# A change to a kernel

A Trainium2 kernel in raw Bass. Each change is traced through the code before it is run; then its result is given, and at the end why.

## The inputs

From the reference program:

~~~python
kernel_name = 'mk_vit_tower_d1_tok_img768_r4_0978e2'
~~~

The reference program's inputs, by name, type and shape:

~~~text
x: float32 [64, 3, 224, 224]
L0_tok_W: float32 [192, 768]
L0_tok_b: float32 [192]
L0_tok_class_token: float32 [1, 192]
L0_tok_pos_embed: float32 [197, 192]
L0_attn_w_qkv: float32 [192, 576]
L0_attn_w_proj: float32 [192, 192]
L0_attn_b_proj: float32 [192]
L0_ffn_router_w: float32 [8, 192]
L0_ffn_w1: float32 [8, 192, 768]
L0_ffn_b1: float32 [8, 768]
L0_ffn_w2: float32 [8, 768, 192]
L0_ffn_b2: float32 [8, 192]
~~~

## The kernel

This version passes the check below. Parts that the changes do not touch are left out, as marked.

~~~python
from contextlib import ExitStack
import numpy as np
import concourse.bass as bass
from concourse import mybir
F32 = mybir.dt.float32
F16 = mybir.dt.float16
BF16 = mybir.dt.bfloat16
U16 = mybir.dt.uint16
U32 = mybir.dt.uint32
I32 = mybir.dt.int32
ALU = mybir.AluOpType
ACT = mybir.ActivationFunctionType
AX = mybir.AxisListType
IMGS, CHANS, SIDE, NPATCH = 64, 3, 224, 14
PATCH = SIDE // NPATCH
SEQ = NPATCH * NPATCH + 1
D = 192
DIN = CHANS * PATCH * PATCH
KIN = DIN // 128
HEADS, DH = 12, 16
REACH = 6
TOKENS = IMGS * SEQ
WINDOWS, QUERIES, KEYS = 8, 30, 42
TRIO, QUADS = 3, 4
VKEYS, VCOLS = TRIO * KEYS, HEADS * (DH + 1)
SPAN = WINDOWS * QUERIES
ROWS = SPAN // 2
BLOCKS = -(-TOKENS // SPAN)
GROUPS = -(-BLOCKS // 2)
KEY_WIDTH = SPAN + 2 * REACH
H_RING, QK_RING, RING = 6, 3, 4
TAB_PARTS, TAB_ROWS = 110, 440
assert QUERIES + 2 * REACH == KEYS and TRIO * QUADS == HEADS and TAB_ROWS >= SEQ - 1 + SPAN
EXPERTS, FF = 8, 768
MF = FF // 128
WS = 64.0
EPS = 1e-5
MASKED = -1e30
CHOSEN = 2
NUMBER_AT = 2 * D
WEIGHT_AT = NUMBER_AT + 2
PAYLOAD = WEIGHT_AT + 2 * EXPERTS
BATCH = 384
PARTS = BATCH // 128
REGION = TOKENS + BATCH
SPARE = EXPERTS * REGION
BATCHES = (CHOSEN * TOKENS + EXPERTS * (BATCH - 1)) // BATCH
HEAD = (BATCHES - 2) % 4
HEAD += 4 * (HEAD < 3)
THIRD_UP, THIRD_SHIFT = 171, 9
assert PARTS == 3 and all(n * THIRD_UP >> THIRD_SHIFT == n // 3 for n in range((TOKENS + BATCH) // 128 + 1))
STEPS, COUNTS_READ = 26, 13
PART_AT = (0, 5, 11, COUNTS_READ, STEPS)
STACK = [list(range(128)), list(range(128, 192)) + list(range(64)), list(range(64, 192))]
PRODUCTS = [(0, 0, 0), (1, 1, 0), (2, 2, 0), (0, 0, 1), (1, 1, 1)]
def need(eng, sem, value):
    if not isinstance(value, int) or value > 0:
        eng.wait_ge(sem, value)
def need_apart(eng, sem, value, met):
    eng.wait_ge(*met)
    eng.wait_ge(sem, value)
def pipeline(eng, body):
    for t in range(BLOCKS + 9):
        body(t)
def runs(t, behind):
    return behind <= t < BLOCKS + behind
def tile_rows(block, n):
    return max(0, min(ROWS, TOKENS - SPAN * block - ROWS * n))
def groups(t, behind):
    return (t - behind) // 2, (t - behind) % 2 == 0 and runs(t, behind)
EARLY = 7
def expert_loaded(t):
    if 1 <= t <= EARLY:
        return t - 1
    if BLOCKS <= t < BLOCKS + EXPERTS - EARLY:
        return t - BLOCKS + EARLY
    return None
def vit_tower(nc, xt, w_embed, bias_tab, pos, w_qk, w_v, w_p, b_p, router, w1, b1, w2, b2,
              ident, band, above, numbers, token_no, fill, region_at, out):
    sorted_dram = nc.dram_tensor("sorted_scratch", (SPARE + BATCH, PAYLOAD), U16).ap()
    with ExitStack() as ctx:
        def sb(name, shape, dt):
            return ctx.enter_context(nc.sbuf_tensor(name, shape, dt))
        ident16 = sb("ident16", [128, 128], F16)
        w1s = [sb("w1_hi", [128, EXPERTS, 3, FF], F16), sb("w1_lo", [128, EXPERTS, 2, FF], F16)]
        w2s = [sb("w2_hi", [128, EXPERTS, MF, D], F16), sb("w2_lo", [128, EXPERTS, MF, D], F16)]
        b1s = sb("b1s", [128, EXPERTS, MF], F32)
        ones16 = sb("ones16", [128, 128], F16)
        batch_row = sb("batch_row", [1, BATCHES], I32)
        batch_expert = sb("batch_expert", [1, BATCHES], I32)
        attention_part(nc, xt, w_embed, bias_tab, pos, w_qk, w_v, w_p, b_p, router, w1, w2, b1, ident, band,
                       above, token_no, region_at, numbers, fill, ident16, w1s, w2s, b1s, ones16,
                       batch_row, batch_expert, sorted_dram, out)
        experts_part(nc, sorted_dram, batch_row, batch_expert, ident16, w1s, w2s, b1s, b2, out)
def attention_part(nc, xt, w_embed, bias_tab, pos, w_qk, w_v, w_p, b_p, router, w1, w2, b1, ident, band,
                   above, token_no, region_at, numbers, fill, ident16, w1s, w2s, b1s, ones16,
                   batch_row, batch_expert, sorted_dram, out):
    v_handle = nc.dram_tensor("v_scratch", (BLOCKS * SPAN + 2 * REACH, VCOLS), F32)
    v_dram = v_handle.ap()
    tab_dram = nc.dram_tensor("tab_scratch", (TAB_ROWS, D), F32).ap()
    with ExitStack() as ctx:
        def sb(name, shape, dt):
            return ctx.enter_context(nc.sbuf_tensor(name, shape, dt))
        def pb(name, shape, dt):
            return ctx.enter_context(nc.psum_tensor(name, shape, dt))
        def sem(name):
            return ctx.enter_context(nc.semaphore(name))
# ... lines 108 to 114 left out
        tab = [sb(f"tab{k}", [ROWS, 2, D], F32) for k in range(2)]
        stage1 = sb("stage1", [128, 3, FF], F32)
        stage2 = sb("stage2", [128, MF, D], F32)
        weights32, weights16 = {"wqk": stage1[:, :, 0:2 * D], "wv": stage2[:, 0:3, :], "wp": stage2[:, 3:6, :]}, {}
        weights32["wr"] = sb("wr32", [128, 3, EXPERTS], F32)[:]
        for name, cols in (("wqk", 2 * D), ("wv", D), ("wp", D), ("wr", EXPERTS)):
# ... lines 121 to 125 left out
        MAP = [1, BATCHES, EXPERTS]
# ... lines 127 to 142 left out
        flat = prob[:].rearrange("p n h c -> p (n h c)")
        late = stage1[:].rearrange("p a c -> p (a c)")
        above32 = flat[:, 0:128]
        bp32 = flat[0:64, 256:256 + D]
        table_sizes = [BATCHES * EXPERTS] * 2 + [BATCHES] * 4 + [EXPERTS] * 4 + [EXPERTS + 1, EXPERTS]
        tables = [late[0:1, sum(table_sizes[:n]):sum(table_sizes[:n + 1])] for n in range(len(table_sizes))]
        begun, passed = (a.rearrange("p (b e) -> p b e", e=EXPERTS) for a in tables[0:2])
        sums, number, base, count, ends, first = tables[2:5], tables[5], tables[6], tables[7], tables[10], tables[11]
# ... lines 151 to 183 left out
        names = ("first_in rows_in tab_set tab_out load_c zero_mem pad_set weights embedded h1_set stats1 aggr1 rstd1 normed1 hi1 lo1 turned1 xT_set qk_done "
                 "qk_hi_set qk_main qk_lo_set k_diag_set v_done v_set v_out v_in norm_done o_hi_set "
                 "max_set scored shifted exp_set prob_turned p_set "
                 "o_lo_set o_turned oT_set proj_done h2_set stats2 aggr2 rstd2 normed2 hi2 lo2 den_set "
                 "pv_done var1 var2 setup1 setup2 turned2 xT2_set routed logit_set step weighed marks_set counted staged split_hi split_lo h2_out "
                 "later_in filled end_set table_step").split()
        s = {n: sem(n) for n in names}
# ... lines 191 to 194 left out
        SENT = 16 * 2 * CHOSEN
        KDMA, VDMA = 16 * HEADS, 16 * TRIO
        def key_halves(h, block):
            chunk, at = (1, DH * h) if h < 8 else (2, 64 + DH * (h - 8))
            to = DH * (h % 8)
            return k_diag[to:to + DH, h], qk16[block % QK_RING][at:at + DH, chunk]
        def nth_load(block):
            return 16 * (block // 2 + 1)
        block = ctx.enter_context(nc.Block())
        @block.sync
        def _(sp):
# ... lines 206 to 214 left out
            def load_tab(block):
                sp.dma_start(tab[block % 2][:], tab_dram[SPAN * block % SEQ:SPAN * block % SEQ + SPAN, :].rearrange("(n p) c -> p n c", n=2))\
                  .then_inc(s_tab[block % 2], 16)
            def load_band(block):
                sp.dma_start(band16[block % 2][:].rearrange("p n c -> p (n c)"), band[block]).then_inc(s_band[block % 2], 16)
# ... lines 220 to 227 left out
            sp.dma_start(v_dram[0:REACH, :], v_diag[0:REACH, 0, :]).then_inc(s["pad_set"], 16)
            sp.dma_start(v_dram[REACH + BLOCKS * SPAN:, :], v_diag[0:REACH, 0, :]).then_inc(s["pad_set"], 16)
            def body(t):
                g, a = t - 2, t - 4
                if runs(t, 4):
                    sp.wait_ge(s["qk_lo_set"], min(a + 2, BLOCKS))
                    need(sp, s["scored"], 2 * a)
                    for h in range(8):
                        sp.dma_start(*key_halves(h, a)).then_inc(s["k_diag_set"], 16)
                if runs(t, 3):
                    load_band(t - 3)
                if runs(t, 0) and t > 0:
                    need(sp, s["embedded"], t - 1)
                    sp.dma_start(patches[t % 2][:], xt[t]).then_inc(s_patch[t % 2], 16)
                    need(sp, s["h1_set"], t - 1)
                    load_tab(t)
                if runs(t, 2):
                    sp.wait_ge(s["v_set"], g + 1)
                    sp.dma_start(v_dram[REACH + SPAN * g:REACH + SPAN * g + SPAN, :].rearrange("(n p) c -> p n c", n=2),
                                 v_rows[:].rearrange("p n h d -> p n (h d)")).then_inc(s["v_out"], 16)
                if runs(t, 4):
                    if a == 0:
                        sp.wait_ge(s["pad_set"], 32)
                    sp.wait_ge(s["v_out"], 16 * min(a + 2, BLOCKS))
                    need(sp, s["pv_done"], a)
                    for r in range(TRIO):
                        src = bass.AP(v_handle, SPAN * a * VCOLS + r * QUADS * (DH + 1),
                                      [[VCOLS, KEYS], [QUERIES * VCOLS, WINDOWS], [1, QUADS * (DH + 1)]])
                        cols = slice(r * QUADS * (DH + 1), (r + 1) * QUADS * (DH + 1))
                        sp.dma_start(v_diag[r * KEYS:(r + 1) * KEYS, :, cols], src).then_inc(s["v_in"], 16)
                if t == EARLY - 1:
                    sp.dma_start(b1s[:], b1).then_inc(s["later_in"], 16)
                if t == BLOCKS + 2:
                    sp.wait_ge(s["embedded"], BLOCKS)
                    sp.dma_start(fill_rows, fill).then_inc(s["later_in"], 16)
                if t == BLOCKS + 3:
                    sp.wait_ge(s["split_lo"], EXPERTS)
                    sp.dma_start(number, numbers).then_inc(s["later_in"], 16)
                    sp.dma_start(base, region_at[0:1, :]).then_inc(s["later_in"], 16)
            pipeline(sp, body)
            sp.wait_ge(s["zero_mem"], 3)
            sp.dma_start(out[TOKENS:TOKENS + BATCH, :].rearrange("(p r) c -> p (r c)", r=PARTS), zero_rows).then_inc(s["filled"], 16)
            sp.wait_ge(s["later_in"], 64)
            sp.dma_start(sorted_dram[SPARE:SPARE + BATCH, :].rearrange("(p r) c -> p r c", r=PARTS), fill_rows).then_inc(s["filled"], 16)
            sp.wait_ge(s["end_set"], 1)
            for e in range(EXPERTS):
                at = sp.value_load(end_i[0:1, e:e + 1], min_val=e * REGION, max_val=e * REGION + TOKENS)
                sp.dma_start(sorted_dram[bass.ds(at, BATCH), :].rearrange("(p r) c -> p r c", r=PARTS), fill_rows)\
                  .then_inc(s["filled"], 16)
            sp.wait_ge(s["filled"], 16 * (EXPERTS + 2))
        @block.gpsimd
        def _(pool):
            pool.memset(half_pow[:], -0.5)
            pool.memset(eps[:], EPS)
            pool.memset(bp32[:], 0.0)
            pool.memset(bp[:], 0.0).then_inc(s["zero_mem"], 1)
            pool.wait_ge(s["zero_mem"], 1)
            pool.memset(ones16[:], 1.0)
# ... lines 286 to 289 left out
            pool.memset(v_diag[:], 0.0)
            pool.memset(v_rows[:], WS)
            pool.memset(k_diag[:], 0.0).then_inc(s["zero_mem"], 1)
            def rsqrt(mv, rs, number, n_th):
                pool.wait_ge(s["aggr" + number], n_th)
                pool.tensor_tensor(mv[:, :, 1], mv[:, :, 1], eps[0:ROWS, :], ALU.add).then_inc(s["var" + number], 1)
                pool.wait_ge(s["var" + number], n_th)
                need(pool, s["normed" + number], n_th - 1)
                pool.tensor_tensor(rs[:], mv[:, :, 1], half_pow[0:ROWS, :], ALU.pow).then_inc(s["rstd" + number], 1)
            def scatter(block, n):
                ring, rows = block // 2 % (RING // 2), tile_rows(block, n)
                for j in range(CHOSEN):
                    at = place[ring][0:rows, 2 * (block % 2) + n, j:j + 1]
                    pool.indirect_dma_start(out=sorted_dram, out_offset=bass.IndirectOffsetOnAxis(ap=at, axis=0),
                                            in_=payload[0:rows, 2 * (block % RING) + n, :], in_offset=None).then_inc(s_sent[block % RING], 16)
            def body(t):
                f, c, d, b = t, t - 4, t - 5, t - 6
                if runs(t, 6):
                    pool.wait_ge(s["hi2"], b + 1)
                    at = 2 * (b % RING)
                    dst = payload[:, at:at + 2, :].bitcast(F16)
                    pool.tensor_tensor(dst[:, :, D:2 * D], xn2[:], dst[:, :, 0:D], ALU.subtract).then_inc(s["lo2"], 1)
                if t == BLOCKS + 2:
                    pool.wait_ge(s["embedded"], BLOCKS)
                    pool.memset(zero_rows, 0.0).then_inc(s["zero_mem"], 1)
                if runs(t, 0):
                    rsqrt(mv1, rs1, "1", f + 1)
                if runs(t, 9):
                    scatter(t - 9, 1)
                if runs(t, 0):
                    pool.wait_ge(s["hi1"], f + 1)
                    need(pool, s["turned1"], f)
                    pool.tensor_tensor(xs1[:, :, D:], xn1[:], xs1[:, :, 0:D], ALU.subtract).then_inc(s["lo1"], 1)
                if runs(t, 5):
                    rsqrt(mv2, rs2, "2", d + 1)
                if runs(t, 8):
                    pool.wait_ge(s["step"], STEPS * ((t - 8) // 2 + 1))
                if runs(t, 4):
                    pool.wait_ge(s["o_hi_set"], c + 1)
                    need(pool, s["o_turned"], c)
                    pool.tensor_tensor(os_[:, :, D:], on[:], os_[:, :, 0:D], ALU.subtract).then_inc(s["o_lo_set"], 1)
                if runs(t, 8):
                    scatter(t - 8, 0)
            pipeline(pool, body)
            for k in range(RING):
                pool.wait_ge(s_sent[k], SENT * len(range(k, BLOCKS, RING)))
        @block.scalar
        def _(act):
            act.wait_ge(s["load_c"], 16 * 8)
            act.copy(ident16[:], identf[:])
            act.copy(identb[:], identf[:])
            act.copy(above16[:], above32).then_inc(s["setup2"], 1)
            for name, w in weights32.items():
                act.mul(weights16[name][0][:], w, WS).then_inc(s["weights"], 1)
            act.wait_ge(s["setup1"], 32)
            for row in (0, 32):
                act.mul(bp[row:row + 1, :], bp32[row:row + 1, :], WS).then_inc(s["weights"], 1)
            def pieces(bank):
                return bank[:].bitcast(F16)[:, 0:6 * ROWS].rearrange("p (n c r) -> p n c r", n=2, c=3)
            def body(t):
                f, g, a, c, d, b = t, t - 1, t - 3, t - 4, t - 5, t - 6
                e = expert_loaded(t)
                if e is not None:
                    if e == 0:
                        act.wait_ge(s["setup2"], 2)
                    need(act, s["split_lo"], e)
                    act.dma_start(stage1[:], w1[e]).then_inc(s["staged"], 16)
                    act.dma_start(stage2[:], w2[e]).then_inc(s["staged"], 16)
                if runs(t, 3):
                    act.wait_ge(s["qk_lo_set"], min(a + 2, BLOCKS))
                    need(act, s["scored"], 2 * a)
                    for h in range(8, HEADS):
                        act.dma_start(*key_halves(h, a)).then_inc(s["k_diag_set"], 16)
                if runs(t, 4):
                    act.wait_ge(s["shifted"], 2 * (c + 1))
                    act.activation(flat, flat, ACT.Exp, scale=DH ** -0.5 / (WS * WS)).then_inc(s["exp_set"], 1)
                if runs(t, 6):
                    act.wait_ge(s["normed2"], b + 1)
                    need(act, s_sent[b % RING], SENT * (b // RING))
                    at = 2 * (b % RING)
                    act.copy(payload[:, at:at + 2, 0:D].bitcast(F16), xn2[:]).then_inc(s["hi2"], 1)
                grp, due = groups(t, 8)
                if due:
                    act.wait_ge(s["step"], STEPS * grp + PART_AT[1] + 2)
                    act.activation(ratio[:], second[:], ACT.Exp).then_inc(s["weighed"], 1)
                if runs(t, 1):
                    act.wait_ge(s["turned1"], g + 1)
# ... lines 377 to 392 left out
                if runs(t, 6):
# ... lines 394 to 396 left out
                    at = 2 * (b % 2)
                    act.mul(logit[:, at:at + 2, :], far[0:ROWS, 0:2 * EXPERTS].rearrange("p (n e) -> p n e", n=2), 1.0 / WS)\
                       .then_inc(s["logit_set"], 1)
                if runs(t, 1):
                    act.wait_ge(s["qk_done"], g + 1)
                    need(act, s["scored"], 2 * (g - 2))
                    act.copy(qk16[g % QK_RING][:, :, 0, REACH:REACH + SPAN], qk[:, 0:3, 0:SPAN]).then_inc(s["qk_hi_set"], 1)
                    act.wait_ge(s["v_done"], g + 1)
                    need(act, s["v_out"], 16 * g)
                    if t == 1:
                        act.wait_ge(s["zero_mem"], 2)
                    act.copy(v_rows[:, :, :, 0:DH], token_bank[0:ROWS, 0:2 * D].rearrange("p (n x e) -> p n x e", n=2, e=DH)).then_inc(s["v_set"], 1)
                if runs(t, 0):
                    act.wait_ge(s["normed1"], f + 1)
                    need(act, s["turned1"], f)
                    act.copy(xs1[:, :, 0:D], xn1[:]).then_inc(s["hi1"], 1)
                if runs(t, 5):
                    act.wait_ge(s["h2_set"], d + 1)
                    at = SPAN * d
                    if d < BLOCKS - 1:
                        act.dma_start(out[at:at + SPAN, :].rearrange("(n p) c -> p n c", n=2), h2[:]).then_inc(s["h2_out"], 16)
                    else:
                        for n in range(2):
                            rows = tile_rows(d, n)
                            act.dma_start(out[at + ROWS * n:at + ROWS * n + rows, :], h2[0:rows, n, :]).then_inc(s["h2_out"], 16)
                if e is not None:
                    act.wait_ge(s["staged"], 32 * (e + 1))
                    act.mul(w1s[0][:, e], stage1[:], WS)
                    act.mul(w2s[0][:, e], stage2[:], WS).then_inc(s["split_hi"], 1)
                if runs(t, 4):
                    act.wait_ge(s["norm_done"], c + 1)
                    need(act, s["o_turned"], c)
                    act.copy(os_[:, :, 0:D], on[:]).then_inc(s["o_hi_set"], 1)
            pipeline(act, body)
            act.wait_ge(s["h2_out"], 16 * (BLOCKS + 1))
        @block.vector
        def _(dve):
            dve.wait_ge(s["rows_in"], 32)
            dve.tensor_tensor(bias_rows, bias_rows, pos_rows, ALU.add).then_inc(s["tab_set"], 1)
            def statistics(h, st, mv, number, n_th):
                need(dve, s["rstd" + number], n_th - 1)
                for n in range(2):
                    ins = dve.bn_stats(st[:, n, :], h[:, n, :])
                ins.then_inc(s["stats" + number], 1)
                need_apart(dve, s["stats" + number], n_th, (s["rows_in"], 32))
                for n in range(2):
                    ins = dve.bn_aggr(mv[:, n, :], st[:, n, :])
                ins.then_inc(s["aggr" + number], 1)
            def normalise(h, mv, rs, xn, number, n_th):
                dve.wait_ge(s["rstd" + number], n_th)
                need(dve, s["lo" + number], n_th - 1)
                for n in range(2):
                    ins = dve.tensor_scalar(xn[:, n, :], h[:, n, :], mv[:, n, 0:1], rs[:, n:n + 1], ALU.subtract, ALU.mult)
                ins.then_inc(s["normed" + number], 1)
            def over_experts(x):
                return x[:].unsqueeze(2).to_broadcast(T8)
            def route_steps(grp, part):
                gk, ring, tiles = grp % 2, grp % (RING // 2), 2 * min(2, BLOCKS - 2 * grp)
                count = [PART_AT[part]]
                def then(ins):
                    count[0] += 1
                    ins.then_inc(s["step"], 1)
                    dve.wait_ge(s["step"], STEPS * grp + count[0])
                def choose(j):
                    then(dve.tensor_reduce(best[:], tmp[:], AX.X, ALU.max))
                    then(dve.tensor_tensor(chosen[j][:], tmp[:], over_experts(best), ALU.is_equal))
                ranks = rank[:].unsqueeze(1).to_broadcast(T8)
                if part == 0:
                    dve.wait_ge(s["logit_set"], min(2 * grp + 2, BLOCKS))
                    then(dve.tensor_reduce(top[:], logit[:], AX.X, ALU.max))
                    then(dve.tensor_tensor(logit[:], logit[:], over_experts(top), ALU.subtract))
                    then(dve.scalar_tensor_tensor(out=tmp[:], in0=logit[:], scalar=0.0, in1=ranks, op0=ALU.is_ge, op1=ALU.mult))
                    choose(0)
                if part == 1:
                    then(dve.scalar_tensor_tensor(out=logit[:], in0=chosen[0][:], scalar=MASKED, in1=logit[:], op0=ALU.mult, op1=ALU.add))
                    then(dve.tensor_reduce(second[:], logit[:], AX.X, ALU.max))
                    then(dve.tensor_tensor(tmp[:], logit[:], over_experts(second), ALU.is_ge))
                    then(dve.tensor_tensor(tmp[:], tmp[:], ranks, ALU.mult))
                    choose(1)
                    dve.tensor_tensor(marks[:], chosen[0][:], chosen[1][:], ALU.add).then_inc(s["marks_set"], 1)
                if part == 2:
                    dve.wait_ge(s["counted"], grp + 1)
                    old, new = region_end[gk], region_end[1 - gk]
                    then(dve.tensor_tensor(tmp[:], counts[:, 0:4, :], old[0:ROWS, :].unsqueeze(1).to_broadcast(T8), ALU.add))
                    then(dve.tensor_tensor(new[0:ROWS, :], counts[:, 4, :], old[0:ROWS, :], ALU.add))
                if part == 3:
                    for j in range(CHOSEN):
                        then(dve.tensor_tensor(scaled[j][:], chosen[j][:], tmp[:], ALU.mult))
                        then(dve.tensor_reduce(place_f[:, :, j], scaled[j][:], AX.X, ALU.add))
                    then(dve.tensor_scalar(place[ring][:, 0:tiles], place_f[:, 0:tiles], 0.0, None, ALU.add))
                    dve.wait_ge(s["weighed"], grp + 1)
                    then(dve.tensor_scalar(best[:], ratio[:], 1.0, None, ALU.add))
                    then(dve.reciprocal(best[:], best[:]))
                    then(dve.tensor_tensor(ratio[:], ratio[:], best[:], ALU.mult))
                    for j, share in enumerate((best, ratio)):
                        then(dve.scalar_tensor_tensor(out=scaled[j][:], in0=chosen[j][:], scalar=1.0 / WS, in1=over_experts(share),
                                                      op0=ALU.mult, op1=ALU.mult))
                    mine = payload[:, 4 * ring:4 * ring + tiles, :]
                    then(dve.tensor_tensor(mine[:, :, WEIGHT_AT:PAYLOAD].bitcast(F32), scaled[0][:, 0:tiles], scaled[1][:, 0:tiles], ALU.add))
                    then(dve.tensor_scalar(mine[:, :, NUMBER_AT:WEIGHT_AT].bitcast(U32).rearrange("p n c -> p (n c)"), token_at[:, 0:tiles], 0.0, None, ALU.add))
                    then(dve.tensor_scalar(token_at[:], token_at[:], 2.0 * SPAN, None, ALU.add))
                assert count[0] == PART_AT[part + 1], count[0]
            def body(t):
                f, g, a, c, d, b = t, t - 1, t - 3, t - 4, t - 5, t - 6
# ... lines 501 to 507 left out
                    dve.wait_ge(s["embedded"], f + 1)
                    dve.wait_ge(s_tab[f % 2], nth_load(f))
                    dve.tensor_tensor(h1[f % H_RING][:], near[0:ROWS, 0:2 * D].rearrange("p (n c) -> p n c", n=2), tab[f % 2][:],
                                      ALU.add).then_inc(s["h1_set"], 1)
                    dve.wait_ge(s["h1_set"], f + 1)
                    statistics(h1[f % H_RING], st1, mv1, "1", f + 1)
                if due:
                    route_steps(grp, 2)
                if runs(t, 0):
                    normalise(h1[f % H_RING], mv1, rs1, xn1, "1", f + 1)
                if t == 0:
                    for n, name in enumerate(weights32):
                        dve.wait_ge(s["weights"], n + 1)
                        hi, lo = weights16[name]
                        dve.scalar_tensor_tensor(out=lo[:], in0=weights32[name][:, 0:2, :], scalar=WS, in1=hi[:, 0:2, :],
                                                 op0=ALU.mult, op1=ALU.subtract)
                    dve.wait_ge(s["weights"], 6)
                    dve.scalar_tensor_tensor(out=bp[32:33, :], in0=bp32[32:33, :], scalar=WS, in1=bp[32:33, :],
                                             op0=ALU.mult, op1=ALU.subtract).then_inc(s["setup2"], 1)
                if due:
                    route_steps(grp, 3)
                if due_0:
                    route_steps(grp_0, 0)
                if runs(t, 1):
                    dve.wait_ge(s["qk_hi_set"], g + 1)
                    new, old = qk16[g % QK_RING], qk16[(g - 1) % QK_RING]
                    dve.tensor_tensor(new[:, :, 1, REACH:REACH + SPAN], qk[:, 0:3, 0:SPAN], new[:, :, 0, REACH:REACH + SPAN],
                                      ALU.subtract).then_inc(s["qk_main"], 1)
                    if g == 0:
                        dve.wait_ge(s["qk_main"], 1)
                        dve.tensor_copy(new[:, 1:3, :, REACH + SPAN:], new[:, 1:3, :, REACH:2 * REACH]).then_inc(s["qk_lo_set"], 1)
                    else:
                        dve.tensor_copy(new[:, 1:3, :, 0:REACH], old[:, 1:3, :, SPAN:SPAN + REACH])
                        dve.wait_ge(s["qk_main"], g + 1)
                        dve.tensor_copy(old[:, 1:3, :, REACH + SPAN:], new[:, 1:3, :, REACH:2 * REACH]).then_inc(s["qk_lo_set"], 1)
                if runs(t, 5):
                    dve.wait_ge(s["proj_done"], d + 1)
                    need(dve, s["h2_out"], 16 * d)
                    dve.scalar_tensor_tensor(out=h2[:].rearrange("p n c -> p (n c)"), in0=far[0:ROWS, 0:2 * D], scalar=1.0 / WS,
                                             in1=h1[d % H_RING][:].rearrange("p n c -> p (n c)"), op0=ALU.mult, op1=ALU.add).then_inc(s["h2_set"], 1)
                    dve.wait_ge(s["h2_set"], d + 1)
                    statistics(h2, st2, mv2, "2", d + 1)
                if runs(t, 4):
                    dve.wait_ge(s["pv_done"], c + 1)
                    o = mixed[:, 0:2 * VCOLS].rearrange("p (n h e) -> p n h e", n=2, h=HEADS)
                    dve.reciprocal(rden[:], o[:, :, :, DH]).then_inc(s["den_set"], 1)
                    dve.wait_ge(s["den_set"], c + 1)
                    need(dve, s["o_lo_set"], c)
                    dve.tensor_tensor(on[:].rearrange("p n (h e) -> p n h e", h=HEADS), o[:, :, :, 0:DH],
                                      rden[:].unsqueeze(3).to_broadcast([128, 2, HEADS, DH]), ALU.mult).then_inc(s["norm_done"], 1)
                e = expert_loaded(t)
                if e is not None:
                    dve.wait_ge(s["split_hi"], e + 1)
                    dve.scalar_tensor_tensor(out=w1s[1][:, e], in0=stage1[:, 0:2, :], scalar=WS, in1=w1s[0][:, e, 0:2, :],
                                             op0=ALU.mult, op1=ALU.subtract)
                    dve.scalar_tensor_tensor(out=w2s[1][:, e], in0=stage2[:], scalar=WS, in1=w2s[0][:, e],
                                             op0=ALU.mult, op1=ALU.subtract).then_inc(s["split_lo"], 1)
                if runs(t, 3):
                    for n in range(2):
                        dve.wait_ge(s["scored"], 2 * a + n + 1)
                        dve.tensor_reduce(mx[:, n], scores[:, n, 0:HEADS * KEYS].rearrange("p (h c) -> p h c", c=KEYS), AX.X, ALU.max)\
                           .then_inc(s["max_set"], 1)
                    need(dve, s["prob_turned"], 2 * a)
                    for n in range(2):
                        dve.wait_ge(s["max_set"], 2 * a + n + 1)
                        dve.tensor_tensor(prob[:, n], scores[:, n, 0:HEADS * KEYS].rearrange("p (h c) -> p h c", c=KEYS),
                                          mx[:, n].unsqueeze(2).to_broadcast([128, HEADS, KEYS]), ALU.subtract).then_inc(s["shifted"], 1)
            pipeline(dve, body)
            last_end = region_end[GROUPS % 2]
            dve.wait_ge(s["later_in"], 64)
            dve.tensor_copy(end_i, last_end[0:1, :]).then_inc(s["end_set"], 1)
            steps = [0]
            def then(ins):
                steps[0] += 1
                ins.then_inc(s["table_step"], 1)
                dve.wait_ge(s["table_step"], steps[0])
            then(dve.tensor_tensor(count, last_end[0:1, :], base, ALU.subtract))
            then(dve.tensor_scalar(count_i, count, float(BATCH - 1), None, ALU.add))
            then(dve.tensor_scalar(count_i, count_i, 7, None, ALU.logical_shift_right))
            then(dve.tensor_scalar(count_i, count_i, float(THIRD_UP), None, ALU.mult))
            then(dve.tensor_scalar(count_i, count_i, THIRD_SHIFT, None, ALU.logical_shift_right))
            then(dve.tensor_copy(count, count_i))
            then(dve.memset(ends[:, 0:1], 0.0))
            for e in range(EXPERTS):
                then(dve.tensor_tensor(ends[:, e + 1:e + 2], ends[:, e:e + 1], count[:, e:e + 1], ALU.add))
            then(dve.scalar_tensor_tensor(out=first, in0=ends[:, 0:EXPERTS], scalar=-float(BATCH), in1=base, op0=ALU.mult, op1=ALU.add))
            then(dve.tensor_scalar(first, first, -float(SPARE), None, ALU.add))
            each = number.unsqueeze(2).to_broadcast(MAP)
            then(dve.tensor_tensor(begun, each, ends[:, 0:EXPERTS].unsqueeze(1).to_broadcast(MAP), ALU.is_ge))
            then(dve.tensor_tensor(passed, each, ends[:, 1:EXPERTS + 1].unsqueeze(1).to_broadcast(MAP), ALU.is_ge))
            then(dve.tensor_reduce(sums[0], passed, AX.X, ALU.add))
            then(dve.tensor_scalar(batch_expert[:], sums[0], float(EXPERTS - 1), None, ALU.min))
            then(dve.tensor_tensor(begun, begun, passed, ALU.subtract))
            then(dve.tensor_reduce(sums[1], begun, AX.X, ALU.add))
            then(dve.tensor_tensor(begun, begun, first.unsqueeze(1).to_broadcast(MAP), ALU.mult))
            then(dve.tensor_reduce(sums[2], begun, AX.X, ALU.add))
            then(dve.tensor_tensor(sums[1], sums[1], number, ALU.mult))
            then(dve.scalar_tensor_tensor(out=sums[2], in0=sums[1], scalar=float(BATCH), in1=sums[2], op0=ALU.mult, op1=ALU.add))
            then(dve.tensor_scalar(batch_row[:], sums[2], float(SPARE), None, ALU.add))
        @block.tensor
        def _(pe):
            def turn(src, dst, place):
                rows = src.shape[0]
                for n in range(2):
                    for c in range(3):
                        at = place(n, c)
                        ins = pe.transpose(dst[:, at:at + rows], src[:, n, 128 * c:128 * c + 128], ident16[0:rows, 0:rows])
                return ins
            def body(t):
                f, g, a, c, d, b = t, t - 1, t - 3, t - 4, t - 5, t - 6
# ... lines 618 to 622 left out
                def embed(n):
                    for x in range(KIN):
                        ins = pe.matmul(near[0:ROWS, n * D:n * D + D], patches[f % 2][:, x, n * ROWS:n * ROWS + ROWS],
                                        we[:, x, :], start=(x == 0), stop=(x == KIN - 1))
                    return ins
                if runs(t, 0):
                    pe.wait_ge(s_patch[f % 2], nth_load(f))
# ... lines 630 to 633 left out
                if counted:
                    pe.wait_ge(s["marks_set"], grp + 1)
                    pe.wait_ge(s["norm_done"], min(c, BLOCKS))
                    tiles = 2 * min(2, BLOCKS - 2 * grp)
                    for n in range(5):
                        for i in range(min(n + 1, tiles)):
                            rows = tile_rows(2 * grp + i // 2, i % 2)
                            ins = pe.matmul(counts[:, n, :], (above16 if i == n else ones16)[0:rows, 0:ROWS], marks[0:rows, i, :],
                                            start=(i == 0), stop=(i == min(n, tiles - 1)))
                    ins.then_inc(s["counted"], 1)
# ... lines 644 to 658 left out
                if runs(t, 6):
                    pe.wait_ge(s["lo2"], b + 1)
                    if runs(t, 1):
                        pe.wait_ge(s["xT_set"], g + 1)
                    else:
                        pe.wait_ge(s["v_set"], BLOCKS)
                        pe.wait_ge(s["xT2_set"], b)
                    slot_of = 2 * (b % RING)
                    turn(payload[:, slot_of:slot_of + 2, :].bitcast(F16), token_bank[:].bitcast(F16), lambda n, c: (3 * n + c) * ROWS)\
                        .then_inc(s["turned2"], 1)
                if runs(t, 1):
                    pe.wait_ge(s["xT_set"], g + 1)
                    need(pe, s["qk_main"], g)
                    for j in range(3):
                        for i, (x, w, half) in enumerate(PRODUCTS):
                            ins = pe.matmul(qk[:, j, 0:SPAN], wqk[half][:, w, 128 * j:128 * j + 128], xT1[:, x, :],
                                            start=(i == 0), stop=(i == len(PRODUCTS) - 1))
                    ins.then_inc(s["qk_done"], 1)
                if runs(t, 6):
                    pe.wait_ge(s["xT2_set"], b + 1)
                    if runs(t, 5):
                        pe.wait_ge(s["oT_set"], d + 1)
                    else:
                        pe.wait_ge(s["h2_set"], BLOCKS)
                    for n in range(2):
                        for j, (x, w, half) in enumerate(PRODUCTS):
                            ins = pe.matmul(far[0:ROWS, n * EXPERTS:(n + 1) * EXPERTS], xT2[:, n, x, :], wr[half][:, w, :],
                                            start=(j == 0), stop=(j == len(PRODUCTS) - 1))
                    ins.then_inc(s["routed"], 1)
                if runs(t, 1):
                    for n in range(2):
                        for j, (x, w, half) in enumerate(PRODUCTS):
                            ins = pe.matmul(token_bank[0:ROWS, n * D:n * D + D], xT1[:, x, n * ROWS:n * ROWS + ROWS], wv[half][:, w, :],
                                            start=(j == 0), stop=(j == len(PRODUCTS) - 1))
                    ins.then_inc(s["v_done"], 1)
                if runs(t, 5):
# ... lines 695 to 697 left out
                    for n in range(2):
                        dst = far[0:ROWS, n * D:n * D + D]
                        pe.matmul(dst, ones16[:, 0:ROWS], bp[:], start=True, stop=False)
                        for j, (x, w, half) in enumerate(PRODUCTS):
                            ins = pe.matmul(dst, oT[:, x, n * ROWS:n * ROWS + ROWS], wp[half][:, w, :], start=False, stop=(j == len(PRODUCTS) - 1))
                    ins.then_inc(s["proj_done"], 1)
                if runs(t, 4):
# ... lines 705 to 734 left out
def batch_pipeline(eng, body):
    for u in range(HEAD):
        body(u, u % 4, u // 4)
    with eng.Fori(0, (BATCHES - 2 - HEAD) // 4) as p:
        for k in range(HEAD, HEAD + 4):
            body(4 * p + k, k % 4, p + k // 4)
    for u in range(BATCHES - 2, BATCHES):
        body(u, u % 4, u // 4)
def experts_part(nc, sorted_dram, batch_row, batch_expert, ident16, w1s, w2s, b1s, b2, out):
    with ExitStack() as ctx:
        def sb(name, shape, dt):
            return ctx.enter_context(nc.sbuf_tensor(name, shape, dt))
        def pb(name, shape, dt):
            return ctx.enter_context(nc.psum_tensor(name, shape, dt))
        def sem(name):
            return ctx.enter_context(nc.semaphore(name))
# ... lines 751 to 768 left out
        SENT = 16 * PARTS
        block = ctx.enter_context(nc.Block())
        def last(u, back=0):
            return isinstance(u, int) and u >= BATCHES - 1 - back
        def rows_in(eng, k, p):
            eng.wait_ge(s_rows[k], 16 * (p + 1))
        def expert_of(eng, u):
            at = batch_expert[0:1, u:u + 1] if isinstance(u, int) else batch_expert[0:1, bass.ds(u, 1)]
            return eng.value_load(at, min_val=0, max_val=EXPERTS - 1)
        @block.sync
        def _(sp):
            def load(u, k):
                at = batch_row[0:1, u:u + 1] if isinstance(u, int) else batch_row[0:1, bass.ds(u, 1)]
                row = sp.value_load(at, min_val=0, max_val=SPARE)
                sp.dma_start(rows[k][:], sorted_dram[bass.ds(row, BATCH), :].rearrange("(p r) c -> p r c", r=PARTS))\
                  .then_inc(s_rows[k], 16)
# ... lines 785 to 787 left out
            def body(u, k, p):
                if not last(u, 1):
                    need(sp, s["turned"], u - 1)
                    need(sp, s["meta_set"], u - 1)
                    load(u + 2, (k + 2) % 4)
            batch_pipeline(sp, body)
        @block.gpsimd
        def _(pool):
            pool.memset(carrier[:], 0.0).then_inc(s["memory"], 1)
            pool.wait_ge(s["memory"], 1)
            def body(u, k, p):
                pool.wait_ge(s["y_set"], u + 1)
                need(pool, s_sent[1 - k % 2], SENT * (2 * p + (k + 1) // 2))
                need(pool, s["carried"], u)
                pool.tensor_tensor(carrier[:, 1:2], carrier[:, 0:1], carrier[:, 0:1], ALU.mult).then_inc(s["carried"], 1)
                for n in range(PARTS):
                    pool.indirect_dma_start(out=out, out_offset=bass.IndirectOffsetOnAxis(ap=token[k][:, n:n + 1], axis=0),
                                            in_=y[k % 2][:, n, :], in_offset=None, compute_op=ALU.add).then_inc(s_sent[k % 2], 16)
            batch_pipeline(pool, body)
            for k in range(2):
                pool.wait_ge(s_sent[k], SENT * ((BATCHES + 1 - k) // 2))
        @block.scalar
        def _(act):
            def take(u, k):
                act.wait_ge(s["turned"], u + 1)
                need(act, s["up_done"], MF * (u - 1))
                act.copy(xT[k % 2][:].rearrange("p n c r -> p (n c r)"), turned[:].rearrange("p b n -> p (b n)").bitcast(F16)[:, 0:3 * BATCH])\
                   .then_inc(s["xT_set"], 1)
            def gelu(u, k):
                act.wait_ge(s["meta_set"], u + 1)
                for m in range(MF):
                    act.wait_ge(s["up_done"], MF * u + m + 1)
                    need(act, s["lo_done"], MF // 2 * (u - 1) + m // 2 + 1)
                    act.activation(act_out[:, m, :], up[m % 3][:], ACT.Gelu, bias=bias[k % 2][:, m:m + 1], scale=1.0 / WS)\
                       .then_inc(s["gelu_done"], 1)
            take(0, 0)
            take(1, 1)
            gelu(0, 0)
            def body(u, k, p):
                if not last(u, 1):
                    take(u + 2, k + 2)
                if not last(u):
                    gelu(u + 1, k + 1)
            batch_pipeline(act, body)
        @block.vector
        def _(dve):
            def meta(u, k, p):
                e = expert_of(dve, u)
                rows_in(dve, k, p)
                need(dve, s["gelu_done"], MF * (u - 1))
                dve.tensor_scalar(bias[k % 2][:], b1s[:, bass.ds(e, 1), :].rearrange("p a m -> p (a m)"), 0.0, None, ALU.add)
                dve.tensor_scalar(bias2[k][:], b2s[:, bass.ds(e, 1), :].rearrange("p a d -> p (a d)"), WS, None, ALU.mult)
                dve.tensor_scalar(weight[k][:], rows[k][:, :, WEIGHT_AT:PAYLOAD].bitcast(F32)[:, :, bass.ds(e, 1)].rearrange("p n a -> p (n a)"),
                                  0.0, None, ALU.add)
                dve.tensor_copy(token[k][:], rows[k][:, :, NUMBER_AT:WEIGHT_AT].bitcast(U32).rearrange("p n a -> p (n a)"))\
                   .then_inc(s["meta_set"], 1)
            def split(u, k):
                for j in range(MF // 2):
                    m = slice(2 * j, 2 * j + 2)
                    dve.wait_ge(s["gelu_done"], MF * u + 2 * j + 2)
                    need(dve, s["down_done"], u - 1)
                    dve.tensor_copy(g_hi[k % 2][:, m, :], act_out[:, m, :]).then_inc(s["hi_done"], 1)
                    dve.wait_ge(s["hi_done"], MF // 2 * u + j + 1)
                    dve.tensor_tensor(g_lo[k % 2][:, m, :], act_out[:, m, :], g_hi[k % 2][:, m, :], ALU.subtract).then_inc(s["lo_done"], 1)
            dve.wait_ge(s["b2_in"], 16)
            meta(0, 0, 0)
            meta(1, 1, 0)
            split(0, 0)
            def body(u, k, p):
                if not last(u):
                    split(u + 1, k + 1)
                need(dve, s_sent[k % 2], SENT * (2 * p + k // 2))
                if not last(u, 1):
                    meta(u + 2, (k + 2) % 4, p + (k + 2) // 4)
                dve.wait_ge(s["down_done"], u + 1)
                wide = [128, PARTS, D]
                dst = y[k % 2][:]
                dve.tensor_tensor(dst, down[:, :, 0:D], bias2[k][:].unsqueeze(1).to_broadcast(wide), ALU.add).then_inc(s["biased"], 1)
                dve.wait_ge(s["biased"], u + 1)
                dve.tensor_tensor(dst, dst, weight[k][:].unsqueeze(2).to_broadcast(wide), ALU.mult).then_inc(s["y_set"], 1)
            batch_pipeline(dve, body)
        @block.tensor
        def _(pe):
            def turn(u, k, p):
                rows_in(pe, k, p)
                need(pe, s["xT_set"], u)
                for n in range(PARTS):
                    for c in range(3):
                        bank, at = (3 * n + c) // 8, (3 * n + c) % 8 * 128
                        ins = pe.transpose(turned[:, bank, :].bitcast(F16)[:, at:at + 128], rows[k][:, n, 128 * c:128 * c + 128].bitcast(F16), ident16[:])
                ins.then_inc(s["turned"], 1)
            def up_product(u, k, e):
                pe.wait_ge(s["xT_set"], u + 1)
                for m in range(MF):
                    need(pe, s["gelu_done"], MF * u + m - 2)
                    for j, (c, w, h) in enumerate(PRODUCTS):
                        ins = pe.matmul(up[m % 3][:], w1s[h][:, bass.ds(e, 1), w, 128 * m:128 * m + 128].rearrange("p a c -> p (a c)"),
                                        xT[k % 2][:, :, c, :], start=(j == 0), stop=(j == len(PRODUCTS) - 1))
                    ins.then_inc(s["up_done"], 1)
            def down_product(u, k, e):
                pe.wait_ge(s["lo_done"], MF // 2 * (u + 1))
                need(pe, s["biased"], u)
                for n in range(PARTS):
                    dst = down[:, n, 0:D]
                    cols = slice(128 * n, 128 * n + 128)
                    for m in range(MF):
                        high, low = (w2s[h][:, bass.ds(e, 1), m, :] for h in range(2))
                        pe.matmul(dst, g_hi[k % 2][:, m, cols], high, start=(m == 0), stop=False)
                        pe.matmul(dst, g_hi[k % 2][:, m, cols], low, start=False, stop=False)
                        ins = pe.matmul(dst, g_lo[k % 2][:, m, cols], high, start=False, stop=(m == MF - 1))
                ins.then_inc(s["down_done"], 1)
# ... lines 899 to 901 left out
            def body(u, k, p):
                if not last(u, 1):
                    turn(u + 2, (k + 2) % 4, p + (k + 2) // 4)
                if not last(u):
                    up_product(u + 1, k + 1, expert_of(pe, u + 1))
                down_product(u, k, expert_of(pe, u))
# ... lines 908 to 917 left out
    def repeated(a):
        return np.asarray(a)[np.arange(TAB_ROWS) % SEQ].reshape(TAB_PARTS, -1)
    def stacked(w):
        return np.ascontiguousarray(np.asarray(w)[np.array(STACK)].transpose(1, 0, 2))
# ... lines 922 to 958 left out
def kernel(**inputs):
# ... lines 960 to 963 left out
    for name, a in lay_out(**inputs).items():
        a = np.ascontiguousarray(a)
        arrays[f"in_{name}"] = a
        args[name] = nc.dram_tensor(f"in_{name}", a.shape, mybir.dt.from_np(a.dtype), kind="ExternalInput").ap()
    args["out"] = nc.dram_tensor("out_0", (TOKENS + BATCH, D), F32, kind="ExternalOutput").ap()
# ... lines 969 to 972 left out
~~~

## The check

Each version is built for the chip and then run in the instruction-level simulator with its race detector on. The run must end, and the outputs must be finite and agree with the reference within bounds. A version can fail by a data race, a semaphore race, a deadlock, NaN or inf, wrong values, a read of memory that it has not written, or a refusal by the build. The simulator fills memory that was never written with NaN and refuses most reads of bytes that still belong to an earlier tile. The race detector takes semaphore waits and drains, with what follows from them, as order. Queue order serves between TensorE's matmuls and transposes, except in the row-tile case below; on another engine it does not order a compute instruction's write after an earlier compute instruction's read, whatever the distance. It also counts as data races, when nothing orders them, two engines on one PSUM bank and 32-partition quadrant, reads included; two matmuls from different row tiles of one tiling mode into one bank and quadrant; and two Pool instructions in which different Q7 cores both read or both write the same 16 partitions, the cores being counted from each operand's start partition. A wait on an engine's compute instruction covers its earlier compute instructions. Most reads of SBUF or PSUM bytes last written under another tensor's name are refused, padding included.

## Change 1, to the kernel above

~~~diff
--- before.py
+++ after.py
@@ -68,13 +68,12 @@
     return max(0, min(ROWS, TOKENS - SPAN * block - ROWS * n))
 def groups(t, behind):
     return (t - behind) // 2, (t - behind) % 2 == 0 and runs(t, behind)
-EARLY = 7
-def expert_loaded(t):
-    if 1 <= t <= EARLY:
-        return t - 1
-    if BLOCKS <= t < BLOCKS + EXPERTS - EARLY:
-        return t - BLOCKS + EARLY
-    return None
+PIECES = 3
+PIECE_AT = [*range(4, 8), *range(9, BLOCKS, 2)][:PIECES * EXPERTS]
+assert len(PIECE_AT) == PIECES * EXPERTS
+def expert_piece(t):
+    n = PIECE_AT.index(t) if t in PIECE_AT else None
+    return (None, None) if n is None else divmod(n, PIECES)
 def vit_tower(nc, xt, w_embed, bias_tab, pos, w_qk, w_v, w_p, b_p, router, w1, b1, w2, b2,
               ident, band, above, numbers, token_no, fill, region_at, out):
     sorted_dram = nc.dram_tensor("sorted_scratch", (SPARE + BATCH, PAYLOAD), U16).ap()
@@ -255,13 +254,13 @@
                                       [[VCOLS, KEYS], [QUERIES * VCOLS, WINDOWS], [1, QUADS * (DH + 1)]])
                         cols = slice(r * QUADS * (DH + 1), (r + 1) * QUADS * (DH + 1))
                         sp.dma_start(v_diag[r * KEYS:(r + 1) * KEYS, :, cols], src).then_inc(s["v_in"], 16)
-                if t == EARLY - 1:
+                if t == 6:
                     sp.dma_start(b1s[:], b1).then_inc(s["later_in"], 16)
                 if t == BLOCKS + 2:
                     sp.wait_ge(s["embedded"], BLOCKS)
                     sp.dma_start(fill_rows, fill).then_inc(s["later_in"], 16)
-                if t == BLOCKS + 3:
-                    sp.wait_ge(s["split_lo"], EXPERTS)
+                if t == BLOCKS - 2:
+                    sp.wait_ge(s["split_lo"], PIECES * EXPERTS)
                     sp.dma_start(number, numbers).then_inc(s["later_in"], 16)
                     sp.dma_start(base, region_at[0:1, :]).then_inc(s["later_in"], 16)
             pipeline(sp, body)
@@ -348,11 +347,11 @@
                 return bank[:].bitcast(F16)[:, 0:6 * ROWS].rearrange("p (n c r) -> p n c r", n=2, c=3)
             def body(t):
                 f, g, a, c, d, b = t, t - 1, t - 3, t - 4, t - 5, t - 6
-                e = expert_loaded(t)
-                if e is not None:
+                e, piece = expert_piece(t)
+                if piece == 0:
                     if e == 0:
                         act.wait_ge(s["setup2"], 2)
-                    need(act, s["split_lo"], e)
+                    need(act, s["split_lo"], PIECES * e)
                     act.dma_start(stage1[:], w1[e]).then_inc(s["staged"], 16)
                     act.dma_start(stage2[:], w2[e]).then_inc(s["staged"], 16)
                 if runs(t, 3):
@@ -419,9 +418,12 @@
                         for n in range(2):
                             rows = tile_rows(d, n)
                             act.dma_start(out[at + ROWS * n:at + ROWS * n + rows, :], h2[0:rows, n, :]).then_inc(s["h2_out"], 16)
-                if e is not None:
+                if piece == 0:
                     act.wait_ge(s["staged"], 32 * (e + 1))
-                    act.mul(w1s[0][:, e], stage1[:], WS)
+                    act.mul(w1s[0][:, e, 0, :], stage1[:, 0, :], WS).then_inc(s["split_hi"], 1)
+                if piece == 1:
+                    act.mul(w1s[0][:, e, 1:3, :], stage1[:, 1:3, :], WS).then_inc(s["split_hi"], 1)
+                if piece == 2:
                     act.mul(w2s[0][:, e], stage2[:], WS).then_inc(s["split_hi"], 1)
                 if runs(t, 4):
                     act.wait_ge(s["norm_done"], c + 1)
@@ -526,6 +528,15 @@
                                              op0=ALU.mult, op1=ALU.subtract).then_inc(s["setup2"], 1)
                 if due:
                     route_steps(grp, 3)
+                e, piece = expert_piece(t)
+                if e is not None:
+                    dve.wait_ge(s["split_hi"], PIECES * e + piece + 1)
+                    if piece == 2:
+                        ins = dve.scalar_tensor_tensor(out=w2s[1][:, e], in0=stage2[:], scalar=WS, in1=w2s[0][:, e], op0=ALU.mult, op1=ALU.subtract)
+                    else:
+                        ins = dve.scalar_tensor_tensor(out=w1s[1][:, e, piece, :], in0=stage1[:, piece, :], scalar=WS, in1=w1s[0][:, e, piece, :],
+                                                       op0=ALU.mult, op1=ALU.subtract)
+                    ins.then_inc(s["split_lo"], 1)
                 if due_0:
                     route_steps(grp_0, 0)
                 if runs(t, 1):
@@ -555,13 +566,6 @@
                     need(dve, s["o_lo_set"], c)
                     dve.tensor_tensor(on[:].rearrange("p n (h e) -> p n h e", h=HEADS), o[:, :, :, 0:DH],
                                       rden[:].unsqueeze(3).to_broadcast([128, 2, HEADS, DH]), ALU.mult).then_inc(s["norm_done"], 1)
-                e = expert_loaded(t)
-                if e is not None:
-                    dve.wait_ge(s["split_hi"], e + 1)
-                    dve.scalar_tensor_tensor(out=w1s[1][:, e], in0=stage1[:, 0:2, :], scalar=WS, in1=w1s[0][:, e, 0:2, :],
-                                             op0=ALU.mult, op1=ALU.subtract)
-                    dve.scalar_tensor_tensor(out=w2s[1][:, e], in0=stage2[:], scalar=WS, in1=w2s[0][:, e],
-                                             op0=ALU.mult, op1=ALU.subtract).then_inc(s["split_lo"], 1)
                 if runs(t, 3):
                     for n in range(2):
                         dve.wait_ge(s["scored"], 2 * a + n + 1)
~~~

### Trace

1. The diff, hunk by hunk.
 - Hunk 1: `EARLY` and `expert_loaded` go. `PIECES = 3`, `PIECE_AT` and `expert_piece` come in, giving `(e, piece)` or `(None, None)`.
 - Hunk 2 (sync queue): the `b1s` load stays at t = 6. The `number`/`base` loads move from t = BLOCKS + 3 to BLOCKS - 2 and wait for `split_lo` >= 24. These write into `stage1` through `late`.
 - Hunk 3 (scalar queue, top of body): the loads of `stage1`/`stage2` happen only at piece 0, behind `split_lo` >= 3e.
 - Hunk 4 (scalar queue, late in body): three separate multiplies into `w1s[0]` slice 0, `w1s[0]` slices 1:3, and `w2s[0]`. Each increments `split_hi`.
 - Hunk 5 (vector queue, between `route_steps(grp, 3)` and `route_steps(grp_0, 0)`): wait `split_hi`, one subtraction into `w1s[1]` or `w2s[1]`, increment `split_lo`.
 - Hunk 6 (vector queue): the old block after the `runs(t, 4)` normalisation is removed, with its wait on `split_hi`.

2. Schedule numbers. TOKENS = 64 * 197 = 12608, SPAN = 240, so BLOCKS = 53. `PIECE_AT` is 4, 5, 6, 7, then 9, 11, ..., 51 (22 values), cut to 24 entries, so it ends at 47. The assert holds. Expert 0 has t = 4, 5, 6; expert 1 has 7, 9, 11; expert 2 has 13, 15, 17; expert 7 has 43, 45, 47. Every index is in 0..23, so `divmod` gives e in 0..7 and piece in 0..2.

3. Coverage and shapes. Is every part of the weights written? High parts: slice 0, slices 1:3, all of `w2s[0][:, e]`. Low parts: slices 0 and 1 at pieces 0 and 1, then `w2s[1][:, e]`. `w1s[1]` has two slices, so both are filled. The low subtraction of piece 1 reads high slice 1, which the multiply of piece 1 wrote. Operands are SBUF [128, 768] or [128, 6, 192], with fp32 and fp16 inputs as before. All start at partition 0. Nothing illegal appears.

4. Reuse of the staging buffers. Can the load of expert 1 at t = 7 overwrite `stage1` while it is read? `need(act, s["split_lo"], PIECES * e)` asks for 3, which the vector engine reaches only after the piece at t = 6. Each of those subtractions waited for its `split_hi`, so the scalar engine's reads are covered too. For expert 7, at t = 43, the value asked for is 21, reached at t = 41. This closes. The staged count is 32 per expert and is waited for in full, `32 * (e + 1)`, with the next pair held back by `split_lo`. No other load can fill that count.

5. Tables at t = 51. The `number` and `base` loads go into `stage1` after `split_lo` >= 24, which needs the last piece (t = 47). Those reads of `stage1` are finished by then. The vector engine reads the tables after `later_in` >= 64, which is four loads of 16: `b1s`, `fill_rows`, `number`, `base`. The total is unchanged.

6. Now the position of the vector block against the scalar queue. Which instructions on the scalar queue stand before the multiply in one body? After `hi1` comes:
 `if runs(t, 5): act.wait_ge(s["h2_set"], d + 1)` followed by the DMA of `h2`, and only then `if piece == 0` / `if piece == 1` / `if piece == 2`. So the multiply of body t cannot issue before `h2_set` reaches t - 4.

7. Where is `h2_set` incremented? The one printed increment is in the vector body, under `if runs(t, 5)`: `dve.scalar_tensor_tensor(out=h2[:]..., in1=h1[d % H_RING]...).then_inc(s["h2_set"], 1)`. In the vector body the order is now: `route_steps(grp, 3)`, the new wait `dve.wait_ge(s["split_hi"], PIECES * e + piece + 1)`, `route_steps(grp_0, 0)`, the `qk` split, and then this `runs(t, 5)` part. Before the change the wait on `split_hi` stood after it.

8. First trip, t = 4 (e = 0, piece = 0). `runs(4, 5)` is false, so the scalar queue does not wait for `h2_set`. Ahead of the multiply it waits for `shifted` >= 2 (vector body 3), `normed1` >= 5 (vector body 4, before the new block), and `qk_done`/`v_done` of g = 3 from the tensor queue. The printed tensor wait there on the vector queue, `qk_main` >= 3, is met in vector body 3. The `qk_lo_set` wait at the top of the body, with a = 1, asks for 3, also met in body 3. By the printed lines `split_hi` reaches 1 and the vector queue goes on, giving `split_lo` = 1.

9. Second trip, t = 5 (e = 0, piece = 1), d = 0.
 - Vector queue: the new wait asks `split_hi` >= 0 + 1 + 1 = 2. Its value is 1. The queue stops before the `runs(t, 5)` part of body 5.
 - Scalar queue: `runs(5, 5)` is true, so it waits `h2_set` >= 1. Its value is 0, because vector body 5 is the first with d = 0. It stops before `act.mul(w1s[0][:, e, 1:3, :], ...)`, the only source of the second `split_hi`.
 Each queue holds the increment the other waits for. Could either step past its wait? The engines run their own instruction streams (the Trainium skill, page on the architecture), each in order, and the printed increments of `split_hi` are only the three scalar multiplies. Neither wait can be met.

10. Could left-out lines break the cycle? Vector lines 501 to 507, at the head of the body, and scalar lines 377 to 392 and 394 to 396 are unseen. They would have to increment `split_hi` or `h2_set`. An extra `h2_set` increment would already disturb the count used by `dve.wait_ge(s["h2_set"], d + 1)` in the passing code, and no change touches those lines.

11. Had t = 5 passed, the same crossing would recur at 6, 7, 9 and each later piece, since `runs(t, 5)` is true for all of them up to 47. In the old order the vector queue incremented `h2_set` first, so the scalar queue could reach its multiplies.

12. Weighing. Coverage, staging reuse and the table loads close by counts. The wait moved ahead of the `h2_set` producer makes a two-queue cycle at t = 5, independent of timing. No race or wrong value is seen ahead of it. The forecast is a deadlock.

Verdict before the run: it deadlocks (chance of passing: 3 in 100).

### Result

The version deadlocked.

~~~text
DeadlockException: Deadlock detected!
simulate(): machine quiescent with 14 timeline(s) still parked — deadlock:
  Core 0: ACT waits for DVE, DVE waits for ACT.
  The program has branches, so an instruction said to be still to come may never run.
  Core 0: ACT is stuck at I-3135 (DMACopy, kernel.py:416): h2_set (Sem139) is 0 and must be >= 1. DVE I-5486 (TensorScalarPtr, kernel.py:557) would add 1, but comes 4 instructions after I-5479, where DVE is stuck; 52 more instructions would add to it.
  Core 0: DVE is stuck at I-5479 (TensorScalarPtr, kernel.py:537): split_hi (Sem161) is 
~~~

## Trying a fix

Step 9 found this cycle: ACT stuck at `h2_set` 0, needing 1 (line 416); DVE at `split_hi` (line 537, values cut), four instructions before the increment. ACT's multiplies must precede its `h2_set` wait; moving them keeps the subtraction's new place on DVE.

~~~diff
--- before.py
+++ after.py
@@ -410,4 +410,11 @@
                     need(act, s["turned1"], f)
                     act.copy(xs1[:, :, 0:D], xn1[:]).then_inc(s["hi1"], 1)
+                if piece == 0:
+                    act.wait_ge(s["staged"], 32 * (e + 1))
+                    act.mul(w1s[0][:, e, 0, :], stage1[:, 0, :], WS).then_inc(s["split_hi"], 1)
+                if piece == 1:
+                    act.mul(w1s[0][:, e, 1:3, :], stage1[:, 1:3, :], WS).then_inc(s["split_hi"], 1)
+                if piece == 2:
+                    act.mul(w2s[0][:, e], stage2[:], WS).then_inc(s["split_hi"], 1)
                 if runs(t, 5):
                     act.wait_ge(s["h2_set"], d + 1)
@@ -419,11 +426,4 @@
                             rows = tile_rows(d, n)
                             act.dma_start(out[at + ROWS * n:at + ROWS * n + rows, :], h2[0:rows, n, :]).then_inc(s["h2_out"], 16)
-                if piece == 0:
-                    act.wait_ge(s["staged"], 32 * (e + 1))
-                    act.mul(w1s[0][:, e, 0, :], stage1[:, 0, :], WS).then_inc(s["split_hi"], 1)
-                if piece == 1:
-                    act.mul(w1s[0][:, e, 1:3, :], stage1[:, 1:3, :], WS).then_inc(s["split_hi"], 1)
-                if piece == 2:
-                    act.mul(w2s[0][:, e], stage2[:], WS).then_inc(s["split_hi"], 1)
                 if runs(t, 4):
                     act.wait_ge(s["norm_done"], c + 1)
~~~

The failed run shows ACT reaching its `h2_set` wait at t = 5 while DVE stood at `split_hi`, so the multiply placed before that wait can issue. The same holds for later pieces if the left-out ACT and tensor lines need nothing that DVE produces after the subtraction in the same body; `qk_main` and `shifted` are needed only from the body before. Counts and staging guards stay as they were. A later cycle or a hidden race remains a small risk. Chance of passing: 88 in 100.

The patched version passed the check.

The pass confirms that the cycle is gone in the simulator; the patched version was not run on a chip. The patch cures the fault and keeps the pieces and the vector block's place. It gives up starting the `h2` store ahead of that body's staging wait and multiply. "must precede" is too strong: by the printed lines this cycle also goes if the vector block stands after its `runs(t, 5)` part instead, an order that was not run. The forecast rested partly on left-out lines.

## Why change 1 failed

A wait may not stand ahead of an increment that the awaited engine needs first: each engine runs its own stream, as the Trainium skill's page on the architecture states, and runs it in order. In the first kernel the vector wait on `split_hi` stood after the `h2_set` increment, which protected both queues.

A chip would hang too: the Trainium skill's page on debugging hangs lists unsatisfiable semaphore waits as a cause.

The trace in hindsight. The forecast was right. Step 9 decided it, with the queue orders set out in steps 6 and 7. Step 3's list of shapes is incomplete: the piece 1 multiply works on [128, 2, 768]. This does not affect the forecast. Step 8 rightly lets t = 4 through, since `runs(4, 5)` is false. Steps 8 and 10 rested partly on left-out lines. The result settles step 10's doubt for `h2_set`: it stayed at 0, and the blamed instruction plus "52 more" makes the 53 blocks. The 1 that step 9 gives for `split_hi` rests on the code. The pass of the patched version bears out that the left-out lines close no further cycle in the new order.

To carry over. When a wait is moved earlier in one engine's loop body, list the increments that it now precedes, and check whether the engine that issues the awaited increment first waits for any of them, directly or through another engine. When the producer is then moved ahead of such a wait, repeat this for the waits that still stand before it.
